# A change to a kernel

A Trainium2 kernel in raw Bass. Each change is traced through the code before it is run; then its result is given, and at the end why.

## The inputs

The reference program's inputs, by name, type and shape:

~~~text
x: float32 [32, 256, 256]
condB_t: float32 [32]
itok_B_34_63: int32 [32]
fside_Bx16xSxS_0: float32 [32, 16, 256, 256]
condB_dt: float32 [32]
condB_gatescore: float32 [32]
mask_Bx1xSxS_bk0: bool [32, 1, 256, 256]
L0_cond_W1: float32 [128, 512]
L0_cond_b1: float32 [512]
L0_cond_W2: float32 [512, 512]
L0_cond_b2: float32 [512]
L0_cond_Wsc: float32 [512, 256]
L0_cond_bsc: float32 [256]
L0_cond_Wsh: float32 [512, 256]
L0_cond_bsh: float32 [256]
L0_cond_gamma: float32 [256, 256]
L0_cond_beta: float32 [256, 256]
L0_cond_W_in: float32 [256, 256]
L0_cond_b_in: float32 [256]
L0_cond_W_out: float32 [256, 256]
L0_cond_b_out: float32 [256]
L1_cond_W_ada: float32 [256, 512]
L1_cond_b_ada: float32 [512]
L1_cond_Wq: float32 [256, 256]
L1_cond_bq: float32 [256]
L1_cond_Wk: float32 [256, 256]
L1_cond_bk: float32 [256]
L1_cond_Wv: float32 [256, 256]
L1_cond_bv: float32 [256]
L1_cond_Wo: float32 [256, 256]
L1_cond_bo: float32 [256]
L1_cond_W1: float32 [256, 1024]
L1_cond_b1: float32 [1024]
L1_cond_W2: float32 [1024, 256]
L1_cond_b2: float32 [256]
L1_cond_g2: float32 [256]
L1_cond_beta2: float32 [256]
L2_cond_A_grid: float32 [2, 256, 256]
L2_cond_B_grid: float32 [3, 256, 256]
L3_cond_Wq: float32 [256, 256]
L3_cond_bq: float32 [256]
L3_cond_Wk: float32 [256, 256]
L3_cond_bk: float32 [256]
L3_cond_Wv: float32 [256, 256]
L3_cond_bv: float32 [256]
L3_cond_Wo: float32 [256, 256]
L3_cond_bo: float32 [256]
L3_cond_W1: float32 [256, 1024]
L3_cond_b1: float32 [1024]
L3_cond_W2: float32 [1024, 256]
L3_cond_b2: float32 [256]
L3_cond_gamma1: float32 [256]
L3_cond_beta1: float32 [256]
L3_cond_gamma2: float32 [256]
L3_cond_beta2: float32 [256]
~~~

## The kernel

This version passes the check below. Parts that the changes do not touch are left out, as marked.

~~~python
import math
from contextlib import ExitStack
import numpy as np
import concourse.bass as bass
from concourse import mybir
F32 = mybir.dt.float32
F32R = mybir.dt.float32r
BF16 = mybir.dt.bfloat16
FP16 = mybir.dt.float16
U8 = mybir.dt.uint8
I32 = mybir.dt.int32
ALU = mybir.AluOpType
ACT = mybir.ActivationFunctionType
AX = mybir.AxisListType
NEG = -1.0e30
EPS = 1e-5
COLS = {}
_n = 0
for _name, _k in (("b_in", 2), ("bq1", 2), ("bk1", 2), ("bf1", 8), ("bq3", 2), ("bk3", 2), ("bf3", 8),
                  ("g2", 2), ("beta2", 2), ("ga1", 2), ("be1", 2), ("ga2", 2), ("be2", 2),
                  ("c1", 4), ("c2", 4), ("csc", 2), ("csh", 2), ("ada", 4),
                  ("fr0", 1), ("ph0", 1), ("pi0", 1), ("fr1", 1)):
    COLS[_name] = (_n, _n + _k)
    _n += _k
NCOL = _n
ROWS = {n: i for i, n in enumerate(("b_out", "bv1", "bo1", "b21", "bv3", "bo3", "b23"))}
SQUARE = {n: 8192 + 512 * i for i, n in enumerate(("W_in", "W_out", "o1", "o3", "q1", "k1", "v1", "q3", "k3", "v3"))}
class Engine:
    def __init__(self, eng, new_sem, name, cost, signal):
        self.eng, self.new_sem, self.name, self.cost, self.signal = eng, new_sem, name, cost, signal
        self.table = None
        self.seen = {}
        self.sem, self.count, self.n_sems = None, 0, 0
        self.at = 0.0
    def wait(self, tokens):
        for sem, value, _ in tokens:
            if self.seen.get(sem.name, 0) < value:
                self.seen[sem.name] = value
                self.eng.wait_ge(sem, value)
    def when(self, tokens, cost):
        self.at = max([self.at, *(x[2] for x in tokens)]) + cost
        return self.at
    def __call__(self, tokens, fn, cost=None, table=None):
        self.wait(tokens)
        cost = self.cost if cost is None else cost
        if table not in (None, self.table):
            self.table, cost = table, cost + 1.28
        if self.sem is None or self.count >= 4000:
            self.sem, self.count = self.new_sem(f"s_{self.name}{self.n_sems}"), 0
            self.n_sems += 1
        self.count += 1
        fn(self.eng).then_inc(self.sem, 1)
        return (self.sem, self.count, self.when(tokens, cost) + self.signal)
    def go(self, tokens, fn, cost=None, table=None):
        yield max([0.0, *(x[2] for x in tokens)]), self
        return self(tokens, fn, cost, table)
    def send(self, tokens, slot, out, in_, more=False):
        yield max([0.0, *(x[2] for x in tokens)]), self
        return self.dma(tokens, slot, out, in_, more)
    def dma(self, tokens, slot, out, in_, more=False):
        self.wait(tokens if more else [*tokens, (slot[0], slot[1], 0.0)])
        slot[1] += 16
        self.eng.dma_start(out, in_).then_inc(slot[0], 16)
        return (slot[0], slot[1], self.when(tokens, self.cost) + 2.0)
class Buf:
    def __init__(self, t):
        self.t, self.free = t, []
class Ring:
    def __init__(self, tensors):
        self.bufs = [Buf(t) for t in tensors]
    def get(self):
        while not self.bufs:
            yield None
        return self.bufs.pop(0)
    def get_all(self, n):
        while len(self.bufs) < n:
            yield None
        return [self.bufs.pop(0) for _ in range(n)]
    def put(self, buf, tokens):
        buf.free = list(tokens)
        self.bufs.append(buf)
class Shared(Ring):
    def __init__(self, tensors, most):
        super().__init__(tensors)
        self.most, self.oldest, self.held, self.owner = most, 0, {}, {}
    def get(self, b):
        while not self.bufs or b != self.oldest and len(self.bufs) - 1 < self.most - self.held.get(self.oldest, 0):
            yield None
        buf = self.bufs.pop(0)
        self.held[b] = self.held.get(b, 0) + 1
        assert self.held[b] <= self.most
        self.owner[id(buf)] = b
        return buf
    def put(self, buf, tokens):
        self.held[self.owner[id(buf)]] -= 1
        super().put(buf, tokens)
def build(nc, A, OUT, scr, NB=32, NS=4):
    ctx = ExitStack()
    with ctx:
        def sb(name, shape, dt=F32):
            return ctx.enter_context(nc.sbuf_tensor(name, shape, dt))
        def sem(name):
            return ctx.enter_context(nc.semaphore(name))
        def slot(name):
            return [sem(name), 0]
        PE, DV, AC, PL, SP = (Engine(e, sem, n, c, s) for e, n, c, s in (
# ... lines 107 to 117 left out
        caus = sb("caus", [128, 256])
# ... lines 119 to 121 left out
        MU = sb("MU", [128, 512], U8)
        MN = sb("MN", [128, 512], BF16)
        identb = sb("identb", [128, 128], BF16)
        BT = [sb(f"BT{i}", [128, 1024]) for i in range(3)]
        Qs = [sb(f"Qs{i}", [128, 512], F32R) for i in range(3)]
        Ks = [sb(f"Ks{i}", [128, 1024], F32R) for i in range(3)]
        U = Shared([sb(f"U{i}", [128, 512]) for i in range(24)], 8)
        R = Ring([sb(f"R{i}", [128, 512], F32R) for i in range(8)])
        SM = Ring([sb(f"SM{i}", [128, 16]) for i in range(8)])
        PB = Ring([sb(f"PB{i}", [128, 512]) for i in range(4)])
        PH = Ring([sb(f"PH{i}", [128, 512], FP16) for i in range(4)])
        PO = Ring([sb(f"PO{i}", [128, 512], FP16) for i in range(4)])
        VP = Ring([sb(f"VP{i}", [128, 2 * 16 * 52], BF16) for i in range(2)])
        mx = [sb(f"mx{i}", [128, 64]) for i in range(2)]
        RD = Ring([sb(f"RD{i}", [128, 128]) for i in range(2)])
        bank = [ctx.enter_context(nc.psum_tensor(f"bank{i}", [128, 512], F32)) for i in range(8)]
        LB, SB_, TB, VB = Ring(bank[0:3]), Ring(bank[3:5]), Ring(bank[5:7]), Ring(bank[7:8])
# ... lines 139 to 147 left out
        def col(name, i=0):
            a = COLS[name][0] + i
            return cols[:, a:a + 1]
        def row(name):
            return rows[:, ROWS[name] * 256:ROWS[name] * 256 + 256]
        def row2(name):
            return row(name).unsqueeze(1).broadcast_to([128, 2, 256])
        def v2(t):
            return t[:, :].rearrange("p (a n) -> p a n", a=2)
        def f32(t):
            return t[:, :].bitcast(F32)
        def wide(v):
            return v.unsqueeze(1).broadcast_to([128, 2, 256])
        t_id0 = PL([], lambda e: e.memset(ident[:, :], 0.0))
        t_c0 = PL([], lambda e: e.memset(caus[:, :], 0.0))
        t_id = PL([t_id0], lambda e: e.affine_select(out=ident[:, :], in_=ident[:, :], compare_op=ALU.not_equal,
                                                     fill=1.0, base=0, pattern=[[-1, 128]], channel_multiplier=1))
        t_caus = PL([t_c0], lambda e: e.affine_select(out=caus[:, 128:256], in_=caus[:, 128:256],
                                                      compare_op=ALU.is_ge, fill=NEG, base=0,
                                                      pattern=[[-1, 128]], channel_multiplier=1))
# ... lines 168 to 181 left out
        def run(g):
            try:
                while True:
                    next(g)
            except StopIteration as e:
                return e.value
# ... lines 188 to 204 left out
        def half_silu(z, t_z, out):
            h = run(U.get(0))
            n = z.shape[-1]
            t = AC([t_z] + h.free, lambda e: e.activation(h.t[:, 0:n], z, ACT.Tanh))
            t = DV([t], lambda e: e.scalar_tensor_tensor(out=out, in0=h.t[:, 0:n], scalar=1.0, in1=z,
                                                         op0=ALU.add, op1=ALU.mult))
            U.put(h, [t])
            return t
# ... lines 213 to 236 left out
        def small_lin(waits, n_out, n_k, weight, rhs, evac):
            b = run(LB.get())
            for m in range(n_out):
                def mm(e, m=m):
                    for k in range(n_k):
                        last = e.matmul(b.t[:, m * 32:m * 32 + 32], weight(k, m), rhs(k),
                                        start=(k == 0), stop=(k == n_k - 1))
                    return last
                t = PE(waits + b.free, mm)
            t = evac(b.t, t)
            LB.put(b, [t])
            return t
        def evac_half(name, n, dst, plus):
            def go(ps, t):
                for m in range(n):
                    t2 = DV([t, t_cols], lambda e, m=m: e.tensor_scalar(dst[:, m, :], ps[:, m * 32:m * 32 + 32],
                                                                        col(name, m), plus, ALU.add, ALU.mult))
                return t2
            return go
# ... lines 256 to 273 left out
        b_ = run(LB.get())
        def mm(e):
            for k in range(2):
                last = e.matmul(b_.t[0:32, :], hc[:, 8 + k, :], CWA[:, k * 512:k * 512 + 512],
                                start=(k == 0), stop=(k == 1))
            return last
        t_cond = PE([t, t_cw] + b_.free, mm)
        t = DV([t_cond, t_ab0], lambda e: e.tensor_tensor(adar[:, :], b_.t[0:32, :], adab[:, :], ALU.add))
        LB.put(b_, [t])
        t = DV([t], lambda e: e.tensor_scalar(adar[:, 0:256], adar[:, 0:256], 1.0, None, ALU.add))
        t_scr = SP.dma([t], d_scr, scr[:, :], adar[:, :])
        for x in PB.bufs:
            x.free = [t_scr]
        t_x = {}
        def load_x():
            for b in range(NB):
                while b > state["started"] + 1:
                    yield None
                xt = yield from U.get(b)
                xn = yield from U.get(b)
                ab = yield from U.get(b)
                s = d_x[b % 2]
                yield from SP.send(xt.free + xn.free, s, xt.t[:, :], A["xT"][b])
                t = yield from SP.send([], s, xn.t[:, :], A["x"][b], True)
                t2 = yield from SP.send([t_scr] + ab.free, d_ab[b % 2], ab.t[:, :], scr[b, :].unsqueeze(0).broadcast_to([128, 512]))
                t_x[b] = (xt, xn, ab, t, t2)
        SP.dma([], d_cst[3], gT[:, :], A["gT"])
        t_gb = SP.dma([], d_cst[3], bT[:, :], A["bT"], True)
        t_rows = SP.dma([], d_cst[4], rows[:, :], A["rows"].unsqueeze(0).broadcast_to([128, len(ROWS) * 256]))
        s = [run(U.get(0)) for _ in range(2)]
        for i in range(2):
# ... lines 305 to 320 left out
        t = SP.dma(w, d_cst[5], ce[:, 0:48], A["edge"], True)
        t_cf = DV([t], lambda e: e.tensor_tensor(cP[:, :], b1[:, :], a1[:, :], ALU.subtract))
        t_cf = DV([t_cf], lambda e: e.tensor_scalar(cP[:, :], cP[:, :], 0.5, None, ALU.mult))
        t_cf = DV([t], lambda e: e.tensor_tensor(cM[:, :], b1[:, :], a1[:, :], ALU.add))
# ... lines 325 to 327 left out
        def edges(t, base):
            v = t[:, :].rearrange("p (a n) -> p a n", a=2)
            return [v[:, :, 252 * i:252 * i + 4] for i in range(2)]
        def e4(t, i):
            return t.rearrange("p (a i j) -> p a i j", a=2, i=2)[:, :, i, :]
# ... lines 333 to 340 left out
        def several(b, n):
            got = []
            for _ in range(n):
                got.append((yield from U.get(b)))
            return got
        def lin_T(name, X, waits):
            b = yield from LB.get()
            a = SQUARE[name]
            def mm(e):
                for m in range(2):
                    for k in range(2):
                        w = Wf[:, a + k * 256 + m * 128:a + k * 256 + m * 128 + 128]
                        last = e.matmul(b.t[:, m * 256:m * 256 + 256], w, X.t[:, k * 256:k * 256 + 256],
                                        start=(k == 0), stop=(k == 1))
                return last
            return b, (yield from PE.go(waits + [t_wf] + b.free, mm, 1.9))
        def lin_N(name, X, waits):
            b = yield from LB.get()
            a = SQUARE[name]
            def mm(e):
                for m in range(2):
                    for k in range(2):
                        x = X.t[:, k * 256 + m * 128:k * 256 + m * 128 + 128]
                        last = e.matmul(b.t[:, m * 256:m * 256 + 256], x, Wf[:, a + k * 256:a + k * 256 + 256],
                                        start=(k == 0), stop=(k == 1))
                return last
            return b, (yield from PE.go(waits + [t_wf] + b.free, mm, 1.9))
        def split(src, t_src, H, L):
            th = yield from AC.go([t_src] + H.free, lambda e: e.activation(H.t[:, :], src, ACT.Copy))
            tl = yield from PL.go([t_src, th] + L.free,
                                  lambda e: e.tensor_tensor(L.t[:, :], src, f32(H.t), ALU.subtract))
            return tl
        def turn(x, t_x):
            b = yield from LB.get()
            def mm(e):
                for d in range(2):
                    for s in range(2):
                        last = e.transpose(b.t[:, d * 256 + s * 128:d * 256 + s * 128 + 128],
                                           x[:, s * 256 + d * 128:s * 256 + d * 128 + 128], ident[:, :])
                return last
            return b, (yield from PE.go([t_x, t_id] + b.free, mm, 0.45))
        def rstd(v, out, t_v):
            t = yield from PL.go([t_v], lambda e: e.tensor_scalar(out, v, EPS, 1.0, ALU.add, ALU.mult), 0.15)
            return (yield from PL.go([t, t_mh], lambda e: e.tensor_tensor(out, out, mh[:, 0:out.shape[-1]], ALU.pow), 0.57))
        def norm_tokens(x, t_x, out, w_out):
            m = yield from SM.get()
            st, mv, rs = m.t[:, 0:12], m.t[:, 12:16], None
            for s in range(2):
                t = yield from DV.go([t_x] + m.free, lambda e, s=s: e.bn_stats(st[:, s * 6:s * 6 + 6], x[:, s * 256:s * 256 + 256]), 0.35)
            for s in range(2):
                t2 = yield from DV.go([t], lambda e, s=s: e.bn_aggr(mv[:, s * 2:s * 2 + 2], st[:, s * 6:s * 6 + 6]), 0.1)
            t = yield from rstd(mv[:, 1:4:2], st[:, 0:2], t2)
            for s in range(2):
                t3 = yield from DV.go([t] + w_out, lambda e, s=s: e.tensor_scalar(
                    out[:, s * 256:s * 256 + 256], x[:, s * 256:s * 256 + 256], mv[:, 2 * s:2 * s + 1],
                    st[:, s:s + 1], ALU.subtract, ALU.mult), 0.2)
            SM.put(m, [t3])
            return t3
        def norm_all(x, t_x, b, release):
            u = yield from U.get(b)
            h = yield from U.get(b)
            m = yield from SM.get()
            st, mv, g, v, rs = m.t[:, 0:6], m.t[:, 6:8], m.t[:, 8:10], m.t[:, 10:11], m.t[:, 11:12]
            t = yield from DV.go([t_x] + m.free, lambda e: e.bn_stats(st, x[:, :]))
            t = yield from DV.go([t], lambda e: e.bn_aggr(mv, st), 0.1)
            t = yield from DV.go([t], lambda e: e.scalar_tensor_tensor(out=mv[:, 1:2], in0=mv[:, 0:1], scalar=mv[:, 0:1],
                                                         in1=mv[:, 1:2], op0=ALU.mult, op1=ALU.add), 0.1)
            k = yield from LB.get()
            t = yield from PE.go([t, t_ones] + k.free, lambda e: e.matmul(k.t[:, 0:2], ones[:, :], mv, start=True, stop=True), 0.45)
            t = yield from DV.go([t], lambda e: e.tensor_copy(g, k.t[:, 0:2]), 0.15)
            LB.put(k, [t])
            t = yield from DV.go([t], lambda e: e.scalar_tensor_tensor(out=v, in0=g[:, 0:1], scalar=g[:, 0:1], in1=g[:, 1:2],
                                                         op0=ALU.mult, op1=ALU.subtract), 0.1)
            t = yield from DV.go([t], lambda e: e.tensor_scalar(v, v, -1.0, None, ALU.mult), 0.1)
            t_rs = yield from rstd(v, rs, t)
            t = yield from DV.go([t, t_gb] + u.free, lambda e: e.scalar_tensor_tensor(
                out=u.t[:, :], in0=x[:, :], scalar=g[:, 0:1], in1=gT[:, :], op0=ALU.subtract, op1=ALU.mult))
            release(t)
            t = yield from DV.go([t, t_rs], lambda e: e.scalar_tensor_tensor(
                out=u.t[:, :], in0=u.t[:, :], scalar=rs, in1=bT[:, :], op0=ALU.mult, op1=ALU.add))
            SM.put(m, [t])
            for d in range(2):
                t2 = yield from DV.go([t, t_hs, t_hb], lambda e, d=d: e.tensor_scalar(
                    u.t[:, d * 256:d * 256 + 256], u.t[:, d * 256:d * 256 + 256], hs[:, d, b:b + 1],
                    hb[:, d, b:b + 1], ALU.mult, ALU.add), 0.2)
            t = yield from AC.go([t2] + h.free, lambda e: e.activation(h.t[:, :], u.t[:, :], ACT.Tanh), None, "exp")
            t = yield from DV.go([t], lambda e: e.scalar_tensor_tensor(out=u.t[:, :], in0=h.t[:, :], scalar=1.0, in1=u.t[:, :],
                                                         op0=ALU.add, op1=ALU.mult))
            U.put(h, [t])
            return u, t
        live, done = [], set()
        def add(rank, generator):
            live.append([rank, None, generator])
        n_st = len(Qs)
        state = {"n": 0, "stage": [0, 0, 0, 0], "bt": {}, "mx": [[], []], "mn": [], "mu": [], "stacked": 0,
                 "st": [list(t_kz) for _ in Qs], "btfree": [[], [], []], "turn": 0, "started": -1}
        def load_biases():
            for n in range(8 * NB):
                b, j, i = n // 8, n % 8, n % 3
                while state["btfree"][i] is None:
                    yield None
                t = yield from SP.send(state["btfree"][i], d_bt[i], BT[i][:, :], A["bias"][b, j])
                state["btfree"][i] = None
                if j == 0:
                    while state["mn"] is None:
                        yield None
                    tm = yield from SP.send(state["mu"], d_m, MU[:, :], A["mask"][b])
                    state["mu"] = [(yield from PL.go([tm] + state["mn"], lambda e: e.tensor_scalar(MN[:, :], MU[:, :], NEG, 0.0,
                                                                                   ALU.mult, ALU.add), 0.8))]
                    state["mn"] = None
                state["bt"][n] = t
        def heads(x, b, ctx_, V, Qt, Kt, waits):
            causal = x == 3
            if not causal:
                state["turn"] = b + 1
            number = state["n"]
            state["n"] += 1
            mxt, mx_i = mx[number % 2], number % 2
            t_q, t_k, t_v = waits
            stacks = {}
            pairs = [(j, et) for j in range(4) for et in range(2)]
            def stack():
                for j in range(4):
                    i = state["stacked"] % n_st
                    while state["st"][i] is None:
                        yield None
                    state["stacked"] += 1
                    w, state["st"][i] = [t_q, t_k] + state["st"][i], None
                    r = slice(32 * j, 32 * j + 32)
                    q3 = lambda t: t.rearrange("p (a n) -> p a n", a=2)
                    for c, src in enumerate((Qt[0], Qt[1], Qt[0])):
                        t = yield from SP.send(w, d_st[i], f32(Qs[i])[32 * c:32 * c + 32, :], f32(src.t)[r, :], c > 0)
                    for c, src in enumerate((Kt[0], Kt[0], Kt[1])):
                        for h in range(2):
                            p, s = 32 * c + 16 * h, 32 * j + 16 * h
                            t = yield from SP.send(w, d_st[i], q3(f32(Ks[i]))[p:p + 16, :, 256 * h:256 * h + 256],
                                       q3(f32(src.t))[s:s + 16, :, :], True)
                    stacks[j] = (t, i)
                for r in (*Qt, *Kt):
                    R.put(r, [x[0] for x in stacks.values()])
            scores, turned, last_exp = {}, {}, []
            pv = {}
            def stage1(n):
                j, et = pairs[n]
                t_st, i = stacks[j]
                k2 = Ks[i][0:96, et * 512:et * 512 + 512]
                P = []
                if not causal:
                    nb = 8 * b + 2 * j + et
                    while nb not in state["bt"]:
                        yield None
                    bt, t_b = BT[nb % 3], state["bt"].pop(nb)
                for q in range(2):
                    sbk = yield from SB_.get()
                    pb = yield from PB.get()
                    w = 128 if causal and q == 0 else 256
                    rhs = k2.rearrange("p (h k) -> p h k", h=2)[:, :, 0:w]
                    def mm(e, q=q, sbk=sbk, rhs=rhs, w=w):
                        o = sbk.t[:, 0:2 * w].rearrange("p (h k) -> p h k", h=2)
                        last = e.matmul(o, Qs[i][0:96, et * 256 + q * 128:et * 256 + q * 128 + 128], rhs,
                                        start=True, stop=causal)
                        if not causal:
                            mask = MN[:, q * 256:q * 256 + 256].unsqueeze(1).broadcast_to([128, 2, 256])
                            last = e.matmul(o, identb[:, :], mask, start=False, stop=True)
                        return last
                    t = yield from PE.go([t_st] + ([] if causal else state["mu"]) + sbk.free, mm, 0.22 if causal else 0.44)
                    te, tms = [], []
                    for h in range(2):
                        c = 4 * n + 2 * q + h
                        if causal:
                            bias, tb = (caus[:, 128:256] if q == 0 else caus[:, :]), t_caus
                        else:
                            bias, tb = bt[:, q * 512 + h * 256:q * 512 + h * 256 + 256], t_b
                        o = pb.t[:, h * 256:h * 256 + w]
                        tm = yield from DV.go([t, tb] + pb.free + state["mx"][mx_i], lambda e, o=o, sbk=sbk, h=h, w=w, bias=bias, c=c:
                                e.tensor_tensor_reduce(o, sbk.t[:, h * w:h * w + w], bias, -1.0, 3.0e38,
                                                       ALU.add, ALU.min, mxt[:, c:c + 1]), 0.35)
                        tms.append((tm, o, c))
                    SB_.put(sbk, [tm])
                    for tm_, o, c in tms:
                        te.append((yield from AC.go([tm_], lambda e, o=o, c=c: e.activation(
                            o, o, ACT.Exp, scale=-1.0, bias=mxt[:, c:c + 1]), 0.37, "exp")))
                    P.append((pb, te))
                    last_exp.append(te[-1])
                    if q == 1:
                        if et == 1:
                            state["st"][i] = [t]
                        if not causal:
                            state["btfree"][nb % 3] = [tm]
                            if n == 7:
                                state["mn"] = [t]
                scores[n] = P
            def stage2(n):
                P = scores.pop(n)
                out = []
                for h in range(2):
                    tb = yield from TB.get()
                    ph = yield from PH.get()
                    po = yield from PO.get()
                    blocks = [(0, 0), (0, 1), (1, 1)] if causal else [(0, 0), (0, 1), (1, 0), (1, 1)]
                    def mm(e, h=h, tb=tb, blocks=blocks):
                        for c, (k, q) in enumerate(blocks):
                            last = e.transpose(tb.t[:, c * 128:c * 128 + 128],
                                               P[q][0].t[:, h * 256 + k * 128:h * 256 + k * 128 + 128], ident[:, :])
                        return last
                    t = yield from PE.go([P[0][1][h], P[1][1][h], t_id] + tb.free, mm, 0.11 * len(blocks))
                    w = 128 * len(blocks)
                    th = yield from AC.go([t] + ph.free, lambda e, tb=tb, ph=ph, w=w: e.activation(ph.t[:, 0:w], tb.t[:, 0:w],
                                                                                     ACT.Copy), 0.44 if not causal else 0.36)
                    tl = yield from DV.go([th] + po.free, lambda e, tb=tb, ph=ph, po=po, w=w: e.tensor_tensor(
                        po.t[:, 0:w], tb.t[:, 0:w], ph.t[:, 0:w], ALU.subtract), 0.6 if not causal else 0.47)
                    TB.put(tb, [tl])
                    out.append((ph, po, th, tl, blocks))
                for pb, _ in P:
                    PB.put(pb, [t])
                turned[n] = out
            def stage3(n):
                j, et = pairs[n]
                if et == 0:
                    pv["b"] = yield from VB.get()
                vb = pv["b"]
                for h, (ph, po, th, tl, blocks) in enumerate(turned.pop(n)):
                    head = 8 * et + 2 * j + h
                    def mm(e, h=h, ph=ph, po=po, blocks=blocks, head=head):
                        for q in range(2):
                            ks = [(c, k) for c, (k, qq) in enumerate(blocks) if qq == q]
                            o = (q * 4 + et * 2 + h) * 64
                            for i, (c, k) in enumerate(ks):
                                vv = V.t[:, (k * 16 + head) * 52:(k * 16 + head) * 52 + 49]
                                e.matmul(vb.t[:, o:o + 49], ph.t[:, c * 128:c * 128 + 128], vv,
                                         start=(i == 0), stop=False)
                                last = e.matmul(vb.t[:, o:o + 49], po.t[:, c * 128:c * 128 + 128], vv,
                                                start=False, stop=(i == len(ks) - 1))
                        return last
                    t = yield from PE.go([th, tl, t_v] + vb.free, mm, 0.04 * 2 * len(blocks))
                    PH.put(ph, [t])
                    PO.put(po, [t])
                if et == 1:
                    m = yield from SM.get()
                    u = yield from RD.get()
                    pvv = vb.t[:, :].rearrange("p (g c) -> p g c", c=64)
                    t1 = yield from DV.go([t] + m.free, lambda e: e.reciprocal(m.t[:, 0:8].unsqueeze(2), pvv[:, :, 48:49]), 0.12)
                    red = u.t[:, 0:128].rearrange("p (g d) -> p g d", d=16)
                    t2 = yield from DV.go([t] + u.free, lambda e: e.tensor_reduce(
                        red, pvv[:, :, 0:48].rearrange("p g (k d) -> p g d k", k=3), AX.X, ALU.add), 0.47)
                    VB.put(vb, [t1, t2])
                    o = ctx_.t[:, :].rearrange("p (a c) -> p a c", a=4)[:, :, 32 * j:32 * j + 32]\
                        .rearrange("p a (h d) -> p a h d", h=2)
                    t3 = yield from DV.go([t1, t2] + ctx_.free, lambda e: e.tensor_tensor(
                        o, u.t[:, 0:128].rearrange("p (a h d) -> p a h d", a=4, h=2),
                        m.t[:, 0:8].rearrange("p (a h) -> p a h", a=4).unsqueeze(3).broadcast_to([128, 4, 2, 16]),
                        ALU.mult), 0.2)
                    SM.put(m, [t3])
                    RD.put(u, [t3])
                    pv["t"] = t3
            def in_turn(k, stage, ready):
                while state["stage"][k] != number:
                    yield None
                for n in range(len(pairs)):
                    while not ready(n):
                        yield None
                    yield from stage(n)
                if k == 1:
                    state["mx"][mx_i] = last_exp[-1:]
                state["stage"][k] += 1
            def stack_in_turn():
                while state["stage"][0] != number:
                    yield None
                yield from stack()
                state["stage"][0] += 1
            add(0, stack_in_turn())
            add(1, in_turn(1, stage1, lambda n: pairs[n][0] in stacks))
            add(1, in_turn(2, stage2, lambda n: n in scores))
            add(1, in_turn(3, stage3, lambda n: n in turned))
            while state["stage"][3] <= number:
                yield None
            VP.put(V, [pv["t"]])
            return ctx_, pv["t"]
        def qkv(x, b, h, t_h):
            while x == 1 and state["turn"] != b:
                yield None
            ctx_ = yield from U.get(b)
            us = yield from several(b, 2)
            V = yield from VP.get()
            rs = yield from R.get_all(4)
            res, toks = [], []
            for i, (name, sc) in enumerate((("q", 0.25), ("k", 1.0))):
                u, hi, lo = us[i], rs[2 * i], rs[2 * i + 1]
                k, t = yield from lin_T(f"{name}{x}", h, [t_h])
                for m in range(2):
                    t2 = yield from DV.go([t, t_cols] + u.free, lambda e, m=m: e.tensor_scalar(
                        u.t[:, m * 256:m * 256 + 256], k.t[:, m * 256:m * 256 + 256], col(f"b{name}{x}", m), sc,
                        ALU.add, ALU.mult), 0.35)
                LB.put(k, [t2])
                t3 = yield from split(u.t[:, :], t2, hi, lo)
                res.append((hi, lo))
                toks.append(t3)
            U.put(us[1], [toks[1]])
            k, t = yield from lin_N(f"v{x}", h, [t_h])
# ... lines 640 to 643 left out
            for s in range(2):
                vs = V.t[:, s * 832:s * 832 + 832].rearrange("p (h c) -> p h c", c=52)
                us = u.t[:, s * 256:s * 256 + 256].rearrange("p (h d) -> p h d", d=16)
                ta = yield from AC.go([t2] + V.free, lambda e, vs=vs, us=us: e.activation(vs[:, :, 0:16], us, ACT.Copy), 0.31)
                tb = yield from PL.go([ta], lambda e, vs=vs, us=us: e.tensor_tensor(us, us, vs[:, :, 0:16], ALU.subtract), 0.63)
                tc = yield from AC.go([tb], lambda e, vs=vs, us=us: e.activation(vs[:, :, 16:32], us, ACT.Copy), 0.31)
                td = yield from PL.go([tc], lambda e, vs=vs, us=us: e.tensor_tensor(vs[:, :, 32:48], us, vs[:, :, 16:32],
                                                                      ALU.subtract), 0.63)
            U.put(u, [td])
            return ctx_, V, res[0], res[1], (toks[0], toks[1], td)
        def proj_out(b, name, c, t_c, res, t_res):
            h = yield from U.get(b)
            k, t = yield from turn(c.t, t_c)
            U.put(c, [t])
            t = yield from AC.go([t] + h.free, lambda e: e.activation(h.t[:, :], k.t[:, :], ACT.Copy))
            LB.put(k, [t])
            k, t = yield from lin_N(name, h, [t])
            U.put(h, [t])
            t = yield from DV.go([t, t_res], lambda e: e.tensor_tensor(res.t[:, :], k.t[:, :], res.t[:, :], ALU.add))
            LB.put(k, [t])
            return t
        def ffn(x, b, h, t_h, w1, w2, bias):
            act, ts = (yield from several(b, 4)), []
            us = yield from several(b, 2 if x == 1 else 0)
            for g in range(4):
                k, a = (yield from LB.get()), act[g]
                def mm(e):
                    for f in range(2):
                        for d in range(2):
                            c = w1 * 2048 + d * 1024 + (2 * g + f) * 128
                            last = e.matmul(k.t[:, f * 256:f * 256 + 256], Wf[:, c:c + 128],
                                            h.t[:, d * 256:d * 256 + 256], start=(d == 0), stop=(d == 1))
                    return last
                t = yield from PE.go([t_h, t_wf] + k.free, mm, 1.9)
                for f in range(2):
                    t2 = yield from AC.go([t, t_cols] + a.free, lambda e, f=f: e.activation(
                        a.t[:, f * 256:f * 256 + 256], k.t[:, f * 256:f * 256 + 256], ACT.Identity,
                        scale=0.5 if x == 1 else 1.0, bias=col(bias, 2 * g + f)), 0.35)
                LB.put(k, [t2])
                ts.append(t2)
            U.put(h, [t])
            for g in range(4):
                a = act[g]
                if x == 1:
                    u = us[g % 2]
                    t = yield from AC.go([ts[g]] + u.free, lambda e: e.activation(u.t[:, :], a.t[:, :], ACT.Tanh,
                                                                                  scale=1.702), None, "exp")
                    ts[g] = yield from DV.go([t], lambda e: e.scalar_tensor_tensor(
                        out=a.t[:, :], in0=u.t[:, :], scalar=1.0, in1=a.t[:, :], op0=ALU.add, op1=ALU.mult))
                    u.free = [ts[g]]
                elif g == 0:
                    ts[0] = yield from AC.go(ts, lambda e: e.activation(a.t[:, :], a.t[:, :], ACT.Gelu), None, "gelu")
                else:
                    ts[g] = AC([ts[g]], lambda e: e.activation(a.t[:, :], a.t[:, :], ACT.Gelu), None, "gelu")
            for u in us:
                U.put(u, u.free)
            acc = yield from LB.get()
            for g in range(4):
                a = act[g]
                def mm(e):
                    for f in range(2):
                        for q in range(2):
                            c = w2 * 2048 + (2 * g + f) * 256
                            last = e.matmul(acc.t[:, q * 256:q * 256 + 256],
                                            a.t[:, f * 256 + q * 128:f * 256 + q * 128 + 128], Wf[:, c:c + 256],
                                            start=(g == 0 and f == 0 and q == 0), stop=(g == 3 and f == 1),
                                            skip_group_check=True)
                    return last
                t = yield from PE.go([ts[g], t_wf] + acc.free, mm, 1.9)
                U.put(a, [t])
            return acc, t
        def scaled_turn(b, x, t_x, gn, bn):
            h = yield from U.get(b)
            k, t = yield from turn(x.t, t_x)
            U.put(x, [t])
            for d in range(2):
                t2 = yield from AC.go([t, t_cols] + h.free, lambda e, d=d: e.activation(
                    h.t[:, d * 256:d * 256 + 256], k.t[:, d * 256:d * 256 + 256], ACT.Identity,
                    scale=col(gn, d), bias=col(bn, d)), 0.36)
            LB.put(k, [t2])
            return h, t2
        def stream(b):
            state["started"] = b
            while b not in t_x:
                yield None
            xt, xn, ab, t_in, t_ab = t_x.pop(b)
            u, t = yield from norm_all(xt.t, t_in, b, lambda t: U.put(xt, [t]))
            t_xb = yield from PL.go([t_in, t_rows], lambda e: e.tensor_tensor(v2(xn.t), v2(xn.t), row2("b_out"), ALU.add))
# ... lines 732 to 734 left out
            for m in range(2):
                t2 = yield from AC.go([t, t_cols] + y.free, lambda e, m=m: e.activation(
                    y.t[:, m * 256:m * 256 + 256], k.t[:, m * 256:m * 256 + 256], ACT.Identity, bias=col("b_in", m)),
                    0.4)
            LB.put(k, [t2])
# ... lines 740 to 750 left out
            k, t2 = yield from turn(x1.t, t)
            th = yield from AC.go([t2] + h.free, lambda e: e.activation(h.t[:, :], k.t[:, :], ACT.Copy))
            LB.put(k, [th])
            t_r = yield from PL.go([t, t2, t_rows], lambda e: e.tensor_tensor(v2(x1.t), v2(x1.t), row2("bo1"), ALU.add))
            w = yield from qkv(1, b, h, th)
            c, t = yield from heads(1, b, *w)
            t3 = yield from proj_out(b, "o1", c, t, x1, t_r)
# ... lines 758 to 765 left out
            def inner(x, a, z):
                return v2(x)[:, :, a:z]
# ... lines 768 to 774 left out
            def edge(coef, out, t_out):
                ts = []
                for q in range(2):
                    ev = e4(s.t[:, 0:16], q)
                    ta = yield from DV.go([t_f, t_cf] + s.free, lambda e, q=q, ev=ev: e.tensor_tensor(ev, edges(f.t, 0)[q],
                                                                                  e4(coef[:, :], q), ALU.mult))
                    ts.append((yield from DV.go([ta, t_out], lambda e, q=q, ev=ev: e.tensor_reduce(
                        v2(out)[:, :, 255 * q:255 * q + 1], ev.unsqueeze(2), AX.X, ALU.add))))
                return ts
# ... lines 784 to 791 left out
            t_w1 = yield from DV.go([t_h] + w1.free, lambda e: e.tensor_tensor(inner(w1.t, 1, 255), inner(p.t, 2, 256),
                                                                 inner(p.t, 0, 254), ALU.subtract))
            t_we = yield from edge(eg, w1.t, t_re[1])
            SM.put(s, t_we)
            t_w1 = yield from DV.go([t_a, t_w1] + t_we, lambda e: e.tensor_tensor(w1.t[:, :], w1.t[:, :], m.t[:, :], ALU.subtract))
            U.put(m, [t_w1])
            t_w2 = yield from PL.go([t_f, t_w1], lambda e: e.tensor_tensor(p.t[:, :], f.t[:, :], cB0[:, :], ALU.mult))
            H1, L1, H2, L2 = yield from R.get_all(4)
            ta = yield from split(w1.t[:, :], t_w1, H1, L1)
            U.put(w1, [ta])
            tb = yield from split(p.t[:, :], t_w2, H2, L2)
            U.put(p, [tb])
            k = yield from LB.get()
            def mm(e):
                for q in range(2):
                    n = 0
                    for a, hl in ((0, (H1, L1)), (1, (H2, L2))):
                        for w in hl:
                            for kt in range(2):
                                last = e.matmul(k.t[:, q * 256:q * 256 + 256],
                                                Gm[:, a * 512 + kt * 256 + q * 128:a * 512 + kt * 256 + q * 128 + 128],
                                                w.t[:, kt * 256:kt * 256 + 256], start=(n == 0), stop=(n == 7))
                                n += 1
                return last
# ... lines 816 to 845 left out
        def batches(first):
            for b in range(first, NB, NS):
                yield from stream(b)
# ... lines 849 to 878 left out
        SP.wait([(x[0], x[1], 0.0) for x in (*d_out, d_scr)])
def _tiles(a, p=128):
    k = a.shape[0] // p
    return np.ascontiguousarray(a.reshape(k, p, a.shape[1]).transpose(1, 0, 2)).reshape(p, -1)
def _cols(v):
    return v.reshape(-1, 128).T
def _layout(i):
# ... lines 886 to 900 left out
    G = np.zeros((256, 256), f)
# ... lines 902 to 910 left out
    B = i["x"].shape[0]
    grid = lambda a: np.ascontiguousarray(a.reshape(-1, 2, 128, 256).transpose(0, 2, 1, 3)).reshape(-1, 128, 512)
    flip = lambda a: np.ascontiguousarray(a.transpose(1, 0).reshape(2, 128, 256).transpose(1, 0, 2)).reshape(128, 512)
# ... lines 914 to 937 left out
def kernel(**inputs):
# ... lines 939 to 941 left out
    B = arrays["in_x"].shape[0]
    nc = bacc.Bacc("TRN2", target_bir_lowering=False, num_devices=1)
    A = {n[3:]: nc.dram_tensor(n, a.shape, mybir.dt.from_np(a.dtype), kind="ExternalInput").ap()
         for n, a in arrays.items()}
    out = nc.dram_tensor("out_0", (B, 128, 512), F32, kind="ExternalOutput").ap()
    scr = nc.dram_tensor("ada_rows", (32, 512), F32, kind="Internal").ap()
# ... lines 948 to 952 left out
~~~

## The check

Each version is built for the chip and then run in the instruction-level simulator with its race detector on. The run must end, and the outputs must be finite and agree with the reference within bounds. A version can fail by a data race, a semaphore race, a deadlock, NaN or inf, wrong values, a read of memory that it has not written, or a refusal by the build. The simulator fills memory that was never written with NaN and refuses most reads of bytes that still belong to an earlier tile. The race detector takes semaphore waits and drains, with what follows from them, as order. Queue order serves between TensorE's matmuls and transposes, except in the row-tile case below; on another engine it does not order a compute instruction's write after an earlier compute instruction's read, whatever the distance. It also counts as data races, when nothing orders them, two engines on one PSUM bank and 32-partition quadrant, reads included; two matmuls from different row tiles of one tiling mode into one bank and quadrant; and two Pool instructions in which different Q7 cores both read or both write the same 16 partitions, the cores being counted from each operand's start partition. A wait on an engine's compute instruction covers its earlier compute instructions. Most reads of SBUF or PSUM bytes last written under another tensor's name are refused, padding included.

## Change 1, to the kernel above

~~~diff
--- before.py
+++ after.py
@@ -432,7 +432,7 @@
         def add(rank, generator):
             live.append([rank, None, generator])
         n_st = len(Qs)
-        state = {"n": 0, "stage": [0, 0, 0, 0], "bt": {}, "mx": [[], []], "mn": [], "mu": [], "stacked": 0,
+        state = {"n": 0, "stage": [0] * 8, "bt": {}, "mx": [[], []], "mn": [], "mu": [], "masked": -1, "stacked": 0,
                  "st": [list(t_kz) for _ in Qs], "btfree": [[], [], []], "turn": 0, "started": -1}
         def load_biases():
             for n in range(8 * NB):
@@ -447,7 +447,7 @@
                     tm = yield from SP.send(state["mu"], d_m, MU[:, :], A["mask"][b])
                     state["mu"] = [(yield from PL.go([tm] + state["mn"], lambda e: e.tensor_scalar(MN[:, :], MU[:, :], NEG, 0.0,
                                                                                    ALU.mult, ALU.add), 0.8))]
-                    state["mn"] = None
+                    state["mn"], state["masked"] = None, b
                 state["bt"][n] = t
         def heads(x, b, ctx_, V, Qt, Kt, waits):
             causal = x == 3
@@ -478,90 +478,114 @@
                     stacks[j] = (t, i)
                 for r in (*Qt, *Kt):
                     R.put(r, [x[0] for x in stacks.values()])
-            scores, turned, last_exp = {}, {}, []
             pv = {}
-            def stage1(n):
+            banks, sums, probs, turned, highs, pieces = [], [], {}, [], [], {}
+            blocks = [(0, 0), (0, 1), (1, 1)] if causal else [(0, 0), (0, 1), (1, 0), (1, 1)]
+            w_all = 128 * len(blocks)
+            def until(ready):
+                while not ready():
+                    yield None
+            def score(n):
                 j, et = pairs[n]
+                yield from until(lambda: j in stacks and (causal or state["masked"] == b))
                 t_st, i = stacks[j]
-                k2 = Ks[i][0:96, et * 512:et * 512 + 512]
-                P = []
-                if not causal:
-                    nb = 8 * b + 2 * j + et
-                    while nb not in state["bt"]:
-                        yield None
-                    bt, t_b = BT[nb % 3], state["bt"].pop(nb)
+                k2 = Ks[i][0:96, et * 512:et * 512 + 512].rearrange("p (h k) -> p h k", h=2)
                 for q in range(2):
                     sbk = yield from SB_.get()
-                    pb = yield from PB.get()
                     w = 128 if causal and q == 0 else 256
-                    rhs = k2.rearrange("p (h k) -> p h k", h=2)[:, :, 0:w]
-                    def mm(e, q=q, sbk=sbk, rhs=rhs, w=w):
+                    def mm(e):
                         o = sbk.t[:, 0:2 * w].rearrange("p (h k) -> p h k", h=2)
-                        last = e.matmul(o, Qs[i][0:96, et * 256 + q * 128:et * 256 + q * 128 + 128], rhs,
+                        last = e.matmul(o, Qs[i][0:96, et * 256 + q * 128:et * 256 + q * 128 + 128], k2[:, :, 0:w],
                                         start=True, stop=causal)
                         if not causal:
                             mask = MN[:, q * 256:q * 256 + 256].unsqueeze(1).broadcast_to([128, 2, 256])
                             last = e.matmul(o, identb[:, :], mask, start=False, stop=True)
                         return last
-                    t = yield from PE.go([t_st] + ([] if causal else state["mu"]) + sbk.free, mm, 0.22 if causal else 0.44)
-                    te, tms = [], []
+                    t = yield from PE.go([t_st] + ([] if causal else state["mu"]) + sbk.free, mm,
+                                         0.24 if causal else 0.45)
+                    banks.append((sbk, t, w))
+                if et == 1:
+                    state["st"][i] = [t]
+                if not causal and n == 7:
+                    state["mn"] = [t]
+            def bias(n):
+                if not causal:
+                    nb = 8 * b + n
+                    yield from until(lambda: nb in state["bt"])
+                    bt, t_b = BT[nb % 3], state["bt"].pop(nb)
+                for q in range(2):
+                    yield from until(lambda: banks)
+                    pb = yield from PB.get()
+                    sbk, t, w = banks.pop(0)
+                    tms = []
                     for h in range(2):
                         c = 4 * n + 2 * q + h
                         if causal:
-                            bias, tb = (caus[:, 128:256] if q == 0 else caus[:, :]), t_caus
+                            add_, tb = (caus[:, 128:256] if q == 0 else caus[:, :]), t_caus
                         else:
-                            bias, tb = bt[:, q * 512 + h * 256:q * 512 + h * 256 + 256], t_b
+                            add_, tb = bt[:, q * 512 + h * 256:q * 512 + h * 256 + 256], t_b
                         o = pb.t[:, h * 256:h * 256 + w]
-                        tm = yield from DV.go([t, tb] + pb.free + state["mx"][mx_i], lambda e, o=o, sbk=sbk, h=h, w=w, bias=bias, c=c:
-                                e.tensor_tensor_reduce(o, sbk.t[:, h * w:h * w + w], bias, -1.0, 3.0e38,
-                                                       ALU.add, ALU.min, mxt[:, c:c + 1]), 0.35)
-                        tms.append((tm, o, c))
-                    SB_.put(sbk, [tm])
-                    for tm_, o, c in tms:
-                        te.append((yield from AC.go([tm_], lambda e, o=o, c=c: e.activation(
-                            o, o, ACT.Exp, scale=-1.0, bias=mxt[:, c:c + 1]), 0.37, "exp")))
-                    P.append((pb, te))
-                    last_exp.append(te[-1])
-                    if q == 1:
-                        if et == 1:
-                            state["st"][i] = [t]
-                        if not causal:
-                            state["btfree"][nb % 3] = [tm]
-                            if n == 7:
-                                state["mn"] = [t]
-                scores[n] = P
-            def stage2(n):
-                P = scores.pop(n)
-                out = []
+                        tms.append((yield from DV.go(
+                            [t, tb] + pb.free + state["mx"][mx_i],
+                            lambda e: e.tensor_tensor_reduce(o, sbk.t[:, h * w:h * w + w], add_, -1.0, 3.0e38,
+                                                             ALU.add, ALU.min, mxt[:, c:c + 1]),
+                            0.35 if w == 256 else 0.22)))
+                    SB_.put(sbk, tms[1:])
+                    sums.append((pb, tms, w))
+                if not causal:
+                    state["btfree"][nb % 3] = tms[1:]
+            def exponent(n):
+                for q in range(2):
+                    yield from until(lambda: sums)
+                    pb, tms, w = sums.pop(0)
+                    te = []
+                    for h in range(2):
+                        c, o = 4 * n + 2 * q + h, pb.t[:, h * 256:h * 256 + w]
+                        te.append((yield from AC.go([tms[h]], lambda e: e.activation(
+                            o, o, ACT.Exp, scale=-1.0, bias=mxt[:, c:c + 1]), 0.37 if w == 256 else 0.26, "exp")))
+                    probs.setdefault(n, []).append((pb, te))
+                if n == 7:
+                    state["mx"][mx_i] = te[1:]
+            def flip(n):
+                yield from until(lambda: len(probs.get(n, ())) == 2)
+                P = probs.pop(n)
                 for h in range(2):
                     tb = yield from TB.get()
-                    ph = yield from PH.get()
-                    po = yield from PO.get()
-                    blocks = [(0, 0), (0, 1), (1, 1)] if causal else [(0, 0), (0, 1), (1, 0), (1, 1)]
-                    def mm(e, h=h, tb=tb, blocks=blocks):
+                    def mm(e):
                         for c, (k, q) in enumerate(blocks):
                             last = e.transpose(tb.t[:, c * 128:c * 128 + 128],
                                                P[q][0].t[:, h * 256 + k * 128:h * 256 + k * 128 + 128], ident[:, :])
                         return last
-                    t = yield from PE.go([P[0][1][h], P[1][1][h], t_id] + tb.free, mm, 0.11 * len(blocks))
-                    w = 128 * len(blocks)
-                    th = yield from AC.go([t] + ph.free, lambda e, tb=tb, ph=ph, w=w: e.activation(ph.t[:, 0:w], tb.t[:, 0:w],
-                                                                                     ACT.Copy), 0.44 if not causal else 0.36)
-                    tl = yield from DV.go([th] + po.free, lambda e, tb=tb, ph=ph, po=po, w=w: e.tensor_tensor(
-                        po.t[:, 0:w], tb.t[:, 0:w], ph.t[:, 0:w], ALU.subtract), 0.6 if not causal else 0.47)
-                    TB.put(tb, [tl])
-                    out.append((ph, po, th, tl, blocks))
+                    t = yield from PE.go([P[0][1][h], P[1][1][h], t_id] + tb.free, mm, 0.115 * len(blocks))
+                    turned.append((tb, t))
                 for pb, _ in P:
                     PB.put(pb, [t])
-                turned[n] = out
-            def stage3(n):
+            def high(n):
+                for h in range(2):
+                    yield from until(lambda: turned)
+                    ph = yield from PH.get()
+                    tb, t = turned.pop(0)
+                    th = yield from AC.go([t] + ph.free, lambda e: e.activation(ph.t[:, 0:w_all], tb.t[:, 0:w_all],
+                                                                                ACT.Copy), 0.36 if causal else 0.46)
+                    highs.append((tb, ph, th))
+            def low(n):
+                for h in range(2):
+                    yield from until(lambda: highs)
+                    po = yield from PO.get()
+                    tb, ph, th = highs.pop(0)
+                    tl = yield from DV.go([th] + po.free, lambda e: e.tensor_tensor(
+                        po.t[:, 0:w_all], tb.t[:, 0:w_all], ph.t[:, 0:w_all], ALU.subtract), 0.47 if causal else 0.6)
+                    TB.put(tb, [tl])
+                    pieces.setdefault(n, []).append((ph, po, th, tl))
+            def product(n):
                 j, et = pairs[n]
+                yield from until(lambda: len(pieces.get(n, ())) == 2)
                 if et == 0:
                     pv["b"] = yield from VB.get()
                 vb = pv["b"]
-                for h, (ph, po, th, tl, blocks) in enumerate(turned.pop(n)):
+                for h, (ph, po, th, tl) in enumerate(pieces.pop(n)):
                     head = 8 * et + 2 * j + h
-                    def mm(e, h=h, ph=ph, po=po, blocks=blocks, head=head):
+                    def mm(e):
                         for q in range(2):
                             ks = [(c, k) for c, (k, qq) in enumerate(blocks) if qq == q]
                             o = (q * 4 + et * 2 + h) * 64
@@ -593,26 +617,20 @@
                     SM.put(m, [t3])
                     RD.put(u, [t3])
                     pv["t"] = t3
-            def in_turn(k, stage, ready):
+            stages = (score, bias, exponent, flip, high, low, product)
+            def in_turn(k):
                 while state["stage"][k] != number:
                     yield None
-                for n in range(len(pairs)):
-                    while not ready(n):
-                        yield None
-                    yield from stage(n)
-                if k == 1:
-                    state["mx"][mx_i] = last_exp[-1:]
+                if k == 0:
+                    yield from stack()
+                else:
+                    assert state["stage"][3] >= number - 1
+                    for n in range(len(pairs)):
+                        yield from stages[k - 1](n)
                 state["stage"][k] += 1
-            def stack_in_turn():
-                while state["stage"][0] != number:
-                    yield None
-                yield from stack()
-                state["stage"][0] += 1
-            add(0, stack_in_turn())
-            add(1, in_turn(1, stage1, lambda n: pairs[n][0] in stacks))
-            add(1, in_turn(2, stage2, lambda n: n in scores))
-            add(1, in_turn(3, stage3, lambda n: n in turned))
-            while state["stage"][3] <= number:
+            for k in range(8):
+                add(0 if k == 0 else 1, in_turn(k))
+            while state["stage"][7] <= number:
                 yield None
             VP.put(V, [pv["t"]])
             return ctx_, pv["t"]
~~~

### Trace

1. The hunks in order.
 - Hunk 1: `state["stage"]` grows from 4 to 8 counters; `"masked": -1` is new.
 - Hunk 2: `load_biases` sets `masked` to `b` together with `state["mn"] = None`.
 - Hunk 3: `stage1` splits into `score` (PE, banks 3-4), `bias` (DV, banks 3-4 to PB) and `exponent` (AC, in place in PB). `stage2` splits into `flip` (PE, banks 5-6), `high` (AC to PH) and `low` (DV to PO). `stage3` becomes `product` (bank 7). They pass work through the lists `banks`, `sums`, `turned`, `highs` and the dicts `probs`, `pieces`.
 - Hunk 4: eight `in_turn(k)` generators, one assert, and an end test on `stage[7]`. No tile, shape or semaphore is added.

2. Late binding. The defaults `q=q, sbk=sbk, h=h` are gone. Does a lambda see a later loop value? `go` yields, then runs `fn(self.eng)` before returning. The stage is suspended inside `yield from` all that time, so `q`, `h`, `c`, `o`, `sbk`, `add_` keep the current trip's values. Each stage call has its own locals. `product`'s `mm` reads `h, ph, po, head` in the same way, and the later `o = ctx_...` belongs to `product`, while `mm` has its own `o`. No stale capture arises.

3. Can a queued wait have no producer? Tokens exist only after `fn(...).then_inc`, so every `wait_ge` names an increment already issued, whatever the interleaving. Only host-side waits in the generators could stall.

4. Banks 3-4. `score(0)` takes bank3 for q=0 and bank4 for q=1 and appends `(sbk, t, w)`. `bias(0)` pops bank3, issues h=0 and h=1 with token `t`, then runs `SB_.put(sbk, tms[1:])`. `tms[1:]` is the h=1 token; a wait on an engine's compute instruction covers its earlier compute instructions, so h=0 is included. `score(1)` waits on `sbk.free` before writing. PE and DV therefore never meet on one bank and quadrant, a collision which the Trainium skill's "PSUM — Partial Sum Buffer" describes even for different addresses. The start matmul and the mask matmul stay in one `mm`, so their accumulation group is not split by another instruction in that bank.

5. Causal widths. With x=3, q=0: w=128, output columns 0:256, DV reads `h*128:h*128+128` and writes `pb.t[:, h*256:h*256+128]`. `flip` uses blocks (0,0), (0,1), (1,1), so block k=1 of q=0 is never read. `w_all`=384 covers exactly the three transposes. For x=1, w=256 and `w_all`=512, one full bank. No unwritten bytes are touched.

6. PB. `exponent` waits `tms[h]`, the DV write of exactly that half and its column of `mxt`. `flip` waits `P[0][1][h], P[1][1][h]`. It puts both PB buffers with the h=1 transpose token, which covers the h=0 transpose. The next `bias` waits `pb.free`, so its write follows PE's reads and, through them, the AC writes.

7. `mx`. Number N uses `mx[N % 2]`. `bias` waits `state["mx"][mx_i]`, which must be number N-2's last Exp. Is it stored in time, now that seven stages run apart? Score N starts when all 16 bank gets of N-1 happened; two banks exist, so 14 puts by `bias` N-1 preceded. Fourteen PB gets with four buffers need 10 puts by `flip` N-1, hence `exponent` N-1 has begun and `stage[3] >= N-1`. The assert holds for k=1, and also for later k, since each stage consumes the previous one's output. For N=0 it asks 0 >= -1, for N=1 0 >= 0. `exponent` stores `te[1:]` at n=7 before the counter rises, so `bias` N sees the right token and the write after read is closed.

8. The mask. Formerly the matmul ran after `nb in state["bt"]`, which implied that MN was loaded. `score` no longer waits for that. What orders it with the Pool write of MN? `state["masked"] == b` is set with no yield after `state["mu"]` receives the Pool token, and `score` then passes `state["mu"]` to PE. Batch 0: `mn=[]`, MU is loaded, MN is written, masked=0. Batch b+1: `load_biases` waits until `mn` is not None, set by `score(7)` of b to the last mask matmul, and Pool waits on it. MN is neither read early nor overwritten early.

9. Can `masked` skip past b, leaving `score` stuck? It becomes b+1 only after `score(7)` of b. Non-causal calls go in b order through `state["turn"]`. The mask of b also needs the BT slot of 8b, freed by `bias` for 8b-3, which belongs to an earlier call. Nothing behind `score` b is needed, and that wait is made before a bank is taken. No cycle appears.

10. BT. nb = 8b+n equals the old 8b+2j+et, since n=2j+et. Slots nb%3: 0, 1, 2, 0 at the start. `btfree[nb % 3] = tms[1:]` is the q=1, h=1 DV token and covers all four reads. Load n+3 waits on it. The slot cannot be freed before `state["bt"][n]` is set.

11. Qs/Ks. `state["st"][i] = [t]` at et=1 is PE's q=1 token, after both et trips of that j. Stack j=3 reuses the slot of j=0 only then.

12. Banks 5-6, PH, PO. `flip` waits `tb.free` = `[tl]`, and `low` waited `th`, so both the AC and DV reads precede the next transpose. AC and DV do not read that bank together, because `low` waits `th`. `ph.free` is the product's PE token, which followed `tl`, so DV's read of `ph` is closed too. With four PH and four PO given out in head-pair order, `product(n)` needs two of each, and those always belong to the oldest n. `VB` is taken at et=0 and returned at et=1 by one generator at a time. No buffer wait closes on itself.

13. Across calls, stage k of N+1 starts only when `stage[k]` is N+1, so the rings are served in number order. A later call holding both score banks does not block the earlier `bias`, whose banks were already in its own list. `stages[k - 1]` for k=1..7 reaches `product` at 7, and the end test on `stage[7]` guarantees `pv["t"]` exists. The dispatch loop is left out (lines 849 to 878), so it is not judged; `until` yields None just as the old waits did.

14. Weighing. Arithmetic, operands and legality per engine are unchanged. The riskiest new access is PE's read of MN before the bias tile is known to be loaded; `state["masked"] == b` with `state["mu"]` closes it. The second is reuse of `mx`, closed by the PB and bank counts of step 7. The forecast is a pass, with leftover risk in the unprinted scheduler.

Verdict before the run: it passes the check (chance of passing: 93 in 100).

### Result

The version passed the check.

## Why change 1 passed

A near version failed with a data race:

~~~text
RaceCondition: Single-core race (core 0)
WRITE(MN) without proper synchronization with prior op READ(MN) which is PE instruction #268, but this WRITE is only synchronized with PE instructions through #258.
Prior Instruction I-1278 :  PE Matmult out=[dt.float32@bank3_set:[[512, 128], [1, 512]]] in=[dt.bfloat16@MN_set:[[512, 128], [0, 2], [1, 256]], dt.bfloat16@identb_set:[[128, 128], [1, 128]]] start_tensor_calc=False stop_tensor_calc=True tile_size=(128, 128) tile_position=(0, 0)  update:S[s_pe0]++1
[cut]
~~~

From that version to this one:

~~~diff
--- before.py
+++ after.py
@@ -433,5 +433,5 @@
             live.append([rank, None, generator])
         n_st = len(Qs)
-        state = {"n": 0, "stage": [0] * 8, "bt": {}, "mx": [[], []], "mn": [], "mu": [], "stacked": 0,
+        state = {"n": 0, "stage": [0] * 8, "bt": {}, "mx": [[], []], "mn": [], "mu": [], "masked": -1, "stacked": 0,
                  "st": [list(t_kz) for _ in Qs], "btfree": [[], [], []], "turn": 0, "started": -1}
         def load_biases():
@@ -448,5 +448,5 @@
                     state["mu"] = [(yield from PL.go([tm] + state["mn"], lambda e: e.tensor_scalar(MN[:, :], MU[:, :], NEG, 0.0,
                                                                                    ALU.mult, ALU.add), 0.8))]
-                    state["mn"] = None
+                    state["mn"], state["masked"] = None, b
                 state["bt"][n] = t
         def heads(x, b, ctx_, V, Qt, Kt, waits):
@@ -488,5 +488,5 @@
             def score(n):
                 j, et = pairs[n]
-                yield from until(lambda: j in stacks)
+                yield from until(lambda: j in stacks and (causal or state["masked"] == b))
                 t_st, i = stacks[j]
                 k2 = Ks[i][0:96, et * 512:et * 512 + 512].rearrange("p (h k) -> p h k", h=2)
~~~

The change moves the mask matmul out of `stage1`, where `while nb not in state["bt"]` had run first. `load_biases` sets `state["bt"][n]` only after it has issued the Pool write of `MN`, so that wait also proved that the batch's mask was in place. Now the `bt` wait is in `bias`, on the DV side, and `score` can run ahead of it.

What keeps it right is `until(lambda: j in stacks and (causal or state["masked"] == b))`, with `masked` set beside `state["mn"] = None`, after `state["mu"]` holds the Pool token. PE then waits on that token, and the next Pool write waits on the token of `score(7)`.

The near version has only `j in stacks`. The message shows a WRITE of `MN` synchronised with PE only through #258, while PE #268, the mask matmul from `identb` into bank3, had already read `MN`. Likely a batch's `score` was issued before `load_biases` issued that batch's mask write, whose `state["mn"]` could not name the read. The same early read would also use an old mask, or in batch 0 an `MN` not yet written; the message does not show that outcome.

The deciding rule, from the task's check and the message, is that a write must be ordered after every earlier read on another engine.

On a chip. No chip run of this version is shown, and a pass in the simulator leaves that open.

The trace in hindsight. The forecast was right. Step 8 decided it: it notes that the matmul formerly followed `nb in state["bt"]`, and finds the replacement in `masked` plus `state["mu"]`. The near version's race is exactly what those lines stop. Recounted: 14 bank puts and 10 PB puts in step 7, slots 0, 1, 2, 0 in step 10, 384 and 512 columns in step 5; all agree. The pass settles the open doubt of step 13 about the left-out dispatch loop, as far as the simulator goes: the run ended with no deadlock and without tripping the assert.

To carry over. When a stage is split and a host-side wait moves with one half, list everything that wait implied for the other half, such as a shared mask having been written, and find the line that now proves it before the read is issued.
